# A change to a kernel

A Trainium2 kernel in raw Bass. Each change is traced through the code before it is run; then its result is given, and at the end why.

## The inputs

From the reference program:

~~~python
kernel_name = 'mk_gnn_ffn_d2_gnn_r32_637e79'
~~~

The reference program's inputs, by name, type and shape:

~~~text
x: float32 [3125, 256]
src: int32 [53125]
dst: int32 [53125]
L0_gnn_W: float32 [256, 256]
L0_gnn_att_src: float32 [4, 64]
L0_gnn_att_dst: float32 [4, 64]
L0_gnn_bias: float32 [256]
L0_ffn_W_gat: float32 [256, 16]
L0_ffn_att_src: float32 [4, 4]
L0_ffn_att_dst: float32 [4, 4]
L0_ffn_b_gat: float32 [16]
L0_ffn_ln_gamma: float32 [16]
L0_ffn_ln_beta: float32 [16]
L0_ffn_W1: float32 [4, 256, 512]
L0_ffn_b1: float32 [4, 512]
L0_ffn_W2: float32 [4, 512, 256]
L0_ffn_b2: float32 [4, 256]
L0_ffn_edge_index: int32 [2, 32768]
L1_gnn_W_in: float32 [256, 256]
L1_gnn_b_in: float32 [256]
L1_gnn_W_agg: float32 [3, 256, 256]
L1_gnn_W_self: float32 [3, 256, 256]
L1_gnn_b_hid: float32 [3, 256]
L1_gnn_W_out: float32 [256, 256]
L1_gnn_b_out: float32 [256]
L1_ffn_router_w: float32 [8, 256]
L1_ffn_w1: float32 [8, 256, 256]
L1_ffn_b1: float32 [8, 256]
L1_ffn_w2: float32 [8, 256, 256]
L1_ffn_b2: float32 [8, 256]
~~~

## The kernel

This version passes the check below. Parts that the changes do not touch are left out, as marked.

~~~python
import numpy as np
import concourse.bass as bass
from concourse import mybir
from contextlib import ExitStack, contextmanager
FP32 = mybir.dt.float32
F32R = mybir.dt.float32r
FP16 = mybir.dt.float16
BF16 = mybir.dt.bfloat16
I32 = mybir.dt.int32
ALU = mybir.AluOpType
ACT = mybir.ActivationFunctionType
AX = mybir.AxisListType.X
# ... lines 13 to 16 left out
HEADS = 4
# ... lines 18 to 20 left out
C2 = E2 // 128
# ... lines 22 to 28 left out
CHUNKS = 7
# ... lines 30 to 34 left out
W1, W2 = 512, 256
# ... lines 36 to 44 left out
SLOT = 5 * 500
# ... lines 46 to 54 left out
class Chain:
    def __init__(self, eng, sem):
        self.eng, self.sem, self.base, self.k = eng, sem, 0, 0
    def __call__(self, ins):
        self.need(self.mark(ins))
    def mark(self, ins):
        ins.then_inc(self.sem, 1)
        self.k += 1
        return self.k
    def need(self, k):
        self.eng.wait_ge(self.sem, self.base + k)
    @contextmanager
    def loop(self, turns, per):
        base, k = self.base, self.k
        with self.eng.Fori(0, turns) as i:
            self.base, self.k = base + (i * per + k), 0
            yield i
            assert self.k == per, (self.k, per)
        self.base, self.k = base, k + turns * per
def build_model(nc, x, src, dst, gat_W, gat_as, gat_ad, gat_b, rt_W, rt_as, rt_ad, rt_b, rt_gamma, rt_beta,
                f0_W1, f0_b1, f0_W2, f0_b2, rt_edges, gn_Win, gn_bin, gn_Wagg, gn_Wself, gn_bhid, gn_Wout,
                gn_bout, f1_router, f1_W1, f1_b1, f1_W2, f1_b2, out):
    ctx = ExitStack()
    with ctx:
        def sb(name, shape, dt=FP32):
            return ctx.enter_context(nc.sbuf_tensor(name, shape, dt))
        def shared(name, floats, *groups):
            def bytes_of(sh, dt):
                return -(-(2 if dt in (FP16, BF16) else 4) * int(np.prod(sh[1:])) // 32) * 32
            size = -(-4 * floats // 32) * 32
            with nc.sbuf_tensor(name, [128, size // 4], FP32) as first:
                pass
            out = [first]
            for n, group in enumerate(groups):
                stack = ctx if n == len(groups) - 1 else ExitStack()
                out.append([stack.enter_context(nc.sbuf_tensor(k, sh, dt)) for k, sh, dt in group])
                rest = size - sum(bytes_of(sh, dt) for _, sh, dt in group)
                assert rest >= 0, (name, n, rest)
# ... lines 93 to 112 left out
        X = RA[0:P, RA0 // 2:RA0 // 2 + T * D].rearrange("p (t d) -> p t d", d=D)
# ... lines 114 to 117 left out
        at = 0
        def below(n):
            nonlocal at
            at += n
            assert at <= RA0 // 2
            return RA[:, at - n:at]
        s16 = below(3 * T * 16)[0:P].rearrange("p (k t c) -> p k t c", k=3, t=T)
        at = 0
# ... lines 126 to 128 left out
        VR, (V,), (_, FW, ring2, V2, V2a, tab2, onehot2, onehot2f, virt2, virt2s), (_, _, gates0_T, b2_0), (XT, *piece, Z_lo, Wagg), (XT_hi, FW1, W1_hi, W1_lo, hh1_all, b2_1) = shared(
# ... lines 130 to 139 left out
        AM, (am, a32), (am2, RT), (hh_all,), (Z_hi,), (XT_lo,) = shared(
            "AM", 6500,
# ... lines 142 to 146 left out
        SC, (_, onehot1), (row1, Eh, EA, O, XC), (row2, R0, R1), (RD, scaled), (gates1_T,), (_, xn_s, xT_s) = shared(
# ... lines 148 to 159 left out
        idx2 = sb("idx2", [128, 2, 128], I32)
        val2 = sb("val2", [128, 2, 128], FP16)
# ... lines 162 to 168 left out
        ident = sb("ident", [128, 128])
# ... lines 170 to 172 left out
        before = sb("before", [128, 128])
# ... lines 174 to 176 left out
        const = sb("const", [128, 16])
        bits_i = sb("bits_i", [128, 8], I32)
        turn_sign = sb("turn_sign", [128, 8])
# ... lines 180 to 184 left out
        group2 = sb("group2", [128, 32])
        needed1 = sb("needed1", [128, 8], I32)
        needed2 = sb("needed2", [128, 8], I32)
# ... lines 188 to 190 left out
        event2 = sb("event2", [128, 32])
# ... lines 192 to 201 left out
        def carver(big):
            at = 0
            def take(n, dt=FP32):
                nonlocal at
                n += n % 2
                at += n
                assert at <= big.shape[1], at
                part = big[:, at - n:at]
                return part if dt == FP32 else part.bitcast(dt)
            return take
        take = carver(VR)
        zsrc = take(ZW)
        e_src, e_dst = take(C1, I32), take(C1, I32)
        pos_i = take(W1, I32)
        junk = take(T * D)[0:P].rearrange("p (t d) -> p t d", d=D)
        W264 = take(2 * 264)[:, 0:2 * 264].rearrange("p (k n) -> p k n", k=2)
# ... lines 218 to 227 stand in the diff
            s["t"] = [take(W) for _ in range(8)]
# ... lines 229 to 234 stand in the diff
        product = [take(J * HEADS * 65)[0:P, 0:J * HEADS * 65].rearrange("p (t h c) -> p t h c", t=J, h=HEADS) for _ in range(2)]
        e_src2, e_dst2 = take(W2, I32), take(W2, I32)
        rows_T = take(P)[0:HEADS * T, 0:P]
        virt = SC[0:32, 4136 + T * 32:4136 + T * 32 + HEADS * 260 + HEADS]
        F = SC[0:P, 4050:4050 + T * 40].rearrange("p (t h c) -> p t h c", h=HEADS, c=10)
        A_all = SC[0:P, 5100:5100 + T * 20].rearrange("p (t c) -> p t c", c=20)
# ... lines 241 to 249 stand in the diff
        hh1 = hh1_all[:, :].rearrange("p (u m n) -> p u m n", u=2, m=2)
        hidden = (hh, hh1)
        gates_T = (gates0_T, gates1_T)
# ... lines 253 to 256 left out
        bank = [ctx.enter_context(nc.psum_tensor(f"bank{k}", [128, 512], FP32)) for k in range(8)]
        ld_x = sem("ld_x")
        ld_gat = sem("ld_gat")
        ld_edges = sem("ld_edges")
        ld_edges2 = sem("ld_edges2")
# ... lines 262 to 274 left out
        dve_chain = sem("dve_chain")
# ... lines 276 to 280 left out
        NORM = [{k: sem(f"{k}_{i}") for k in names} for i, names in enumerate((("tr", "xT", "h", "hev"), ("xn", "tr", "xT", "h", "hev"), ("xn", "tr", "xT"), ("xn", "tr", "xT", "h", "hev")))]
# ... lines 282 to 285 left out
        asked = sem("asked")
        turned = sem("turned")
# ... lines 288 to 296 left out
        virt_ev = sem("virt_ev")
# ... lines 298 to 300 left out
        cells2_rdy = sem("cells2_rdy")
# ... lines 302 to 370 left out
        assert NZ1 * 2 * 128 * ZW == ACELLS and NZP * 128 * 1750 == PCELLS
# ... lines 372 to 389 left out
        def _(sp):
            def spread(to, of, landed):
                sp.dma_start(to[0:SPREAD], of[0:SPREAD]).then_inc(landed, 16)
                sp.dma_start(to[SPREAD:P], of[SPREAD:P]).then_inc(landed, 16)
            wk = "(k p) n -> p k n"
            sp.wait_ge(idx_mem, 2)
# ... lines 396 to 408 stand in the diff
            sp.dma_start(zeros, zsrc).then_inc(z_row, 16)
            sp.dma_start(W16[:, :, :], rt_W.rearrange(wk, p=128)).then_inc(ld_rt, 16)
            for k, a in enumerate((rt_as, rt_ad)):
                sp.dma_start(row16[:, k, :], a.rearrange("h c -> (h c)").partition_broadcast(P)).then_inc(ld_rt, 16)
            for k, a in enumerate((rt_b, rt_gamma, rt_beta)):
# ... lines 414 to 429 left out
            sp.wait_ge(virt_ev, HEADS + 1)
# ... lines 431 to 468 left out
            def zero_counts(a, b):
                cz = counts[0:PCELLS, 0].rearrange("(k p n) -> k p n", p=128, n=1750)
                for k in range(a, b):
# ... lines 472 to 478 stand in the diff
            for m in range(3):
                load_row(m)
# ... lines 481 to 514 left out
            sp.wait_ge(virt_ev, HEADS + 3)
# ... lines 516 to 528 left out
            def load_group2(c, i):
# ... lines 530 to 535 left out
                to = ring2[:, q % 6 * SLOT:q % 6 * SLOT + SLOT].rearrange("p (s n) -> p s n", s=5)
                sp.dma_start(to[:, :, 0:n], chunk_of(cells2, c)[:, 5 * i:5 * i + 5, 0:n]).then_inc(ld_a[q % 6], 16)
            def arrived2(c):
                sp.wait_ge(landed2, sp.value_load(needed2[0:1, c:c + 1], min_val=1, max_val=128))
# ... lines 540 to 570 left out
            sp.sem_inc(gn_mm, 1)
# ... lines 572 to 586 left out
        def _(pool):
# ... lines 588 to 590 left out
            pool.memset(ident[:, :], 0.0).then_inc(consts, 1)
# ... lines 592 to 597 left out
            pool.affine_select(out=ident[:, :], in_=ident[:, :], compare_op=ALU.not_equal, fill=1.0, base=0,
                               pattern=[[-1, 128]], channel_multiplier=1).then_inc(consts, 1)
            pool.affine_select(out=lower[:, :], in_=ones[:, :], compare_op=ALU.is_gt, fill=0.0, base=0,
                               pattern=[[-1, 128]], channel_multiplier=1).then_inc(consts, 1)
            pool.affine_select(out=tie[:, :, :], in_=tie[:, :, :], compare_op=ALU.is_gt, fill=0.0, base=0,
                               pattern=[[1, 8], [-1, 8]], channel_multiplier=0).then_inc(consts, 1)
            pool.affine_select(out=before[:, :], in_=before[:, :], compare_op=ALU.not_equal, fill=1.0, base=1,
                               pattern=[[-1, 128]], channel_multiplier=1).then_inc(consts, 1)
            pool.affine_select(out=behind[:, :], in_=behind[:, :], compare_op=ALU.not_equal, fill=1.0, base=-1,
# ... lines 607 to 610 left out
            pool.iota(pos_i, pattern=[[1, W1]], base=0, channel_multiplier=W1).then_inc(consts, 1)
            for to, rows, first in ((idx1, 4 * ROWS1, ACELLS), (idx2, 2 * 128, ACELLS), (idxp, 4 * ROWS1, PCELLS)):
                pool.iota(to[:, :, :].rearrange("p a r -> p (a r)"), pattern=[[128, rows]], base=first + 1, channel_multiplier=1).then_inc(consts, 1)
            pool.wait_ge(ld_gat, 64)
            parts = watt.rearrange("p k (h c) -> p k h c", c=64)
            for k, row in enumerate((row_as, row_ad)):
                pool.tensor_tensor(watt, W264[:, :, 0:D], row.unsqueeze(1).to_broadcast([128, 2, D]), ALU.mult).then_inc(att_steps, 1)
                pool.wait_ge(att_steps, 7 * k + 1)
                for i in range(5):
                    half = 32 >> i
                    pool.tensor_tensor(parts[:, :, :, 0:half], parts[:, :, :, 0:half], parts[:, :, :, half:2 * half], ALU.add).then_inc(att_steps, 1)
                    pool.wait_ge(att_steps, 7 * k + 2 + i)
                pool.tensor_tensor(W264[:, :, D + HEADS * k:D + HEADS * k + HEADS], parts[:, :, :, 0], parts[:, :, :, 1], ALU.add).then_inc(att_steps, 1)
                pool.wait_ge(att_steps, 7 * k + 7)
            pool.sem_inc(att_rdy, 1)
            def scatter(cells, at, number, done):
                pool.indirect_dma_start(
                    out=cells, out_offset=bass.IndirectOffsetOnAxis(ap=at, axis=0),
                    in_=number, in_offset=None).then_inc(done, 16)
            def settled(done, n, r, landed):
                pool.wait_ge(done[r % 3], 16 * n * (r // 3 + 1))
                pool.sem_inc(landed, 1)
# ... lines 633 to 642 left out
            pool.wait_ge(cells2_rdy, 1)
            for r in range(128):
                for a in range(2):
                    scatter(cells2, idx2[:, a, r:r + 1], val2[:, a, r:r + 1], sc2[r % 3])
# ... lines 647 to 662 left out
            pool.sem_inc(x_lo, 2)
# ... lines 664 to 674 left out
        def _(pe):
            mm = pe.matmul
            pe.wait_ge(consts, 15)
            def turn(n, of, W, by):
                pe.wait_ge(asked, n)
# ... lines 680 to 688 stand in the diff
                for n in range(a, b):
                    pe.wait_ge(mean0, n + 1)
                    if n >= 2:
                        pe.wait_ge(NORM[0]["xT"], n - 1)
                    for k in range(2):
                        last = pe.transpose(bank[n % 2][:, k * P:(k + 1) * P], X[:, n, k * 128:(k + 1) * 128], ident[0:P, 0:P])
                    last.then_inc(NORM[0]["tr"], 1)
                    if n:
                        first_product(n - 1)
                    if n == T - 1:
                        first_product(n)
# ... lines 700 to 706 left out
            def edges_of(n, s, W):
                pe.wait_ge(asked, n)
                mm(bank[4][:, 0:1], before[:, :], s["keys"][:, W:W + 1], start=True, stop=True)
                mm(bank[4][:, 1:2], behind[:, :], s["keys"][:, 1:2], start=True, stop=True).then_inc(turned, 1)
            def over_all(n, to, of):
                pe.wait_ge(asked, n)
                mm(to, ones[:, :], of, start=True, stop=True).then_inc(turned, 1)
            def turn_two(n, of, W):
                pe.wait_ge(asked, n)
                for k, t in enumerate(of):
                    for a in range(W // 128):
# ... lines 718 to 736 stand in the diff
            over_all(n + 3, bank[4][:, 0:8], scr128[1][:, 0:8])
            turn_two(n + 4, (s["t"][0], s["t"][1]), W1)
            over_all(n + 5, bank[4][:, 0:32], scr128[0][:, 0:32])
            turn_two(n + 6, (s["t"][0], s["t"][1]), W1)
# ... lines 741 to 746 stand in the diff
                    if h < HEADS:
                        last = mm(bank[h][0:32, 0:260], onehot1[0:P, t, :], V[0:P, t, h, :], start=t == 0, stop=t == T - 1)
# ... lines 749 to 766 stand in the diff
                s, n = order_of(c)[i], tiles_of(c)
                pe.wait_ge(cv_rdy, k + 1)
# ... lines 769 to 784 left out
            for m in range(CHUNKS * HEADS):
# ... lines 786 to 793 left out
                assert not rest
            def tiles(i, product=None, done=None):
                s = NORM[i]
                pe.sem_inc(s["tr"], 5)
                if product:
                    pe.sem_inc(s["h"], 2)
                with pe.Fori(0, G) as g:
                    def turn(j):
                        n = g * J + j
                        pe.wait_ge(s["xn"], n + 1)
                        pe.wait_ge(s["xT"], free(n, j))
                        for k in range(2):
                            last = pe.transpose(bank[j % 2][:, k * P:(k + 1) * P], xn_s[:, j, k * 128:(k + 1) * 128], ident[0:P, 0:P])
                        last.then_inc(s["tr"], 1)
# ... lines 808 to 812 left out
                    for j in range(J):
                        turn(j)
# ... lines 815 to 818 left out
            def with_weights(w, width):
                def product(j):
                    for k in range(2):
                        last = mm(bank[2 + j % 2][0:P, 0:width], xT_s[:, j % 2, k, :], w[:, k, :], start=k == 0, stop=k == 1)
                    return last
# ... lines 824 to 830 stand in the diff
            for t in range(T):
                last = mm(bank[7][0:16, 0:128], onehot2[0:P, t, :], V2[0:P, t, :, :].rearrange("p h c -> p (h c)"), start=t == 0, stop=t == T - 1)
# ... lines 833 to 839 left out
            def turn_back(c):
                n = tiles_of(c)
                pe.wait_ge(r_ev, 2 * c + 2)
                for d in range(n):
# ... lines 844 to 846 left out
                    pe.transpose(bank[4 + k % 2][0:P, 0:128], R0[:, d * P:(d + 1) * P], ident[:, :])
                    pe.transpose(bank[4 + k % 2][0:P, 128:192], R1[:, d * P:(d + 1) * P], ident[0:64, 0:64]).then_inc(r_tr, 1)
# ... lines 849 to 865 left out
            def experts(i, n_e, n_m, products, w2):
                s = EX[i]
                for t in range(T):
                    last = pe.transpose(bank[t // 4][0:n_e, (t % 4) * P:(t % 4 + 1) * P], gates[:, t, 0:n_e], ident[0:P, 0:P])
# ... lines 870 to 878 left out
                with pe.Fori(0, G) as g:
                    def up(e):
                        for m in range(n_m):
# ... lines 882 to 884 left out
                            for lo, width, bk in ((0, 3 * P, a), (3 * P, 2 * P, a + 1)):
                                width += width % 2
                                terms = [(w, x, k) for w, x in products for k in range(2)]
                                for n, (w, x, k) in enumerate(terms):
# ... lines 889 to 925 left out
            pe.sem_inc(pc_free, KQ - 1)
            pe.sem_inc(ag_mm, 1)
# ... lines 928 to 931 left out
            with pe.Fori(0, 3) as l:
# ... lines 933 to 940 left out
                pe.sem_inc(pe_steps, 1)
                with pe.Fori(0, NG) as g:
# ... lines 943 to 954 left out
                    pe.sem_inc(pe_steps, 1)
# ... lines 956 to 978 left out
                    FW1[:, 4096:8192].rearrange("p (e k n) -> p e k n", e=8, k=2))
        @block.scalar
# ... lines 981 to 986 stand in the diff
            for n in range(T):
                last = fn(junk[:, n, :], X[:, n, :], ACT.Copy, accum_out=ln[:, 0, n:n + 1])
# ... lines 989 to 1020 left out
            def tiles(i, wide=None, store=None, also=None):
                s = NORM[i]
                act.sem_inc(s["xT"], 2)
                if store:
                    act.sem_inc(s["hev"], 2)
                with act.Fori(0, G) as g:
                    def copy(j):
# ... lines 1028 to 1034 left out
                        if wide:
                            last = fn(wide(n), got, ACT.Copy)
# ... lines 1037 to 1039 left out
                    def take(j):
                        n = g * J + j
                        act.wait_ge(s["h"], n + 3)
                        store(j, n).then_inc(s["hev"], 1)
                    for j in range(J):
                        copy(j)
                        if store and j:
                            take(j - 1)
                    if store:
                        take(J - 1)
# ... lines 1050 to 1064 left out
            for h in range(HEADS):
                fn(virt[0:32, 260 * h:260 * h + 260], bank[h][0:32, 0:260], ACT.Copy).then_inc(virt_ev, 1)
            fn(virt[0:32, 1040:1044], bank[4][0:32, 0:HEADS], ACT.Copy).then_inc(virt_ev, 1)
# ... lines 1068 to 1118 left out
            tiles(1, wide=lambda n: tmajor[:, :, n, :],
# ... lines 1120 to 1126 left out
            fn(virt2[:, 128:192], bank[5][0:16, 0:64], ACT.Copy).then_inc(virt_ev, 1)
            act.wait_ge(virt_mm, HEADS + 3)
            fn(virt2s[:, :], bank[4][0:16, 0:HEADS], ACT.Copy).then_inc(virt_ev, 1)
# ... lines 1130 to 1146 left out
            def experts(i, n_e, n_m):
# ... lines 1148 to 1152 left out
                act.sem_inc(s["act"], 2)
# ... lines 1154 to 1172 left out
            tiles(2, wide=lambda n: tmajor[:, :, n, :])
            act.wait_ge(ld_gn, LD_GN)
            act.sem_inc(in_ev, 1)
# ... lines 1176 to 1180 left out
            for c in range(CHUNKS):
                if c:
                    act.wait_ge(deg_mm, c)
                for d in range(tiles_of(c)):
                    last = fn(diagt[:, d, :], ident[0:P, 0:P], ACT.Copy, scale=rdeg[:, TILES * c + d:TILES * c + d + 1])
                last.then_inc(deg_dg, 1)
            act.sem_inc(gn_rel, 1)
# ... lines 1188 to 1198 left out
            tiles(3, wide=lambda n: tmajor_hi[:, :, n, :], also=x_lo,
# ... lines 1200 to 1202 left out
            act.wait_ge(ld_f1, LD_F1)
            experts(1, 8, 2)
        @block.vector
# ... lines 1206 to 1223 stand in the diff
                step(ts(a, a, -ROUND, None, ALU.add))
            def node(n, p):
                step(ts(p, n, -12.0, 1.0 / T, ALU.add, ALU.mult))
                step(ts(p, p, ROUND, None, ALU.add))
                step(ts(p, p, -ROUND, None, ALU.add))
            def keys_of(s, source, target, C, to):
                n, p, m, q, c = (s["t"][k][:, 0:C] for k in range(5))
                dve.tensor_copy(n, source)
                step(dve.tensor_copy(m, target))
                ts(p, n, -12.0, 1.0 / T, ALU.add, ALU.mult)
                step(ts(q, m, -12.0, 1.0 / T, ALU.add, ALU.mult))
                ts(p, p, ROUND, None, ALU.add)
                step(ts(q, q, ROUND, None, ALU.add))
                ts(p, p, -ROUND, None, ALU.add)
                step(ts(q, q, -ROUND, None, ALU.add))
                stt(n, p, -24.9921875, n, ALU.mult, ALU.add)
                step(stt(m, q, -float(T), m, ALU.mult, ALU.add))
                step(ts(c, m, -1.5, 1.0 / TILES, ALU.add, ALU.mult))
                step(ts(c, c, ROUND, None, ALU.add))
                step(ts(c, c, -ROUND, None, ALU.add))
                step(stt(m, m, float(P), q, ALU.mult, ALU.add))
                step(stt(m, c, float(CS - TILES * P), m, ALU.mult, ALU.add))
                step(stt(to, n, 65536.0, m, ALU.mult, ALU.add))
# ... lines 1247 to 1295 stand in the diff
                    ts(bits_i[:, q:q + 1], consts_i[:, 0:1], q, 1, ALU.logical_shift_right, ALU.bitwise_and)
                ts(consts_i[:, 1:2], consts_i[:, 0:1], 2, None, ALU.logical_shift_right)
                step(ts(consts_i[:, 2:3], consts_i[:, 0:1], 3, None, ALU.logical_shift_right))
                dve.tensor_copy(turn_sign[:, :], bits_i[:, :])
                step(dve.tensor_copy(const[:, 0:3], consts_i[:, 0:3]))
                step(ts(ends[:, :], turn_sign[:, :], -2.0, 1.0, ALU.mult, ALU.add))
                dve.tensor_copy(turn_sign[:, 0:1], ends[:, 0:1])
                tt(turn_sign[:, 1:7], ends[:, 0:6], ends[:, 1:7], ALU.mult)
                step(dve.tensor_copy(turn_sign[:, 7:8], ends[:, 6:7]))
                for q in range(1, 8):
                    last = ts(turns[q - 1], ident[:, :], turn_sign[:, q:q + 1], None, ALU.mult)
                step(last)
            def numbers():
                c = lambda k: const[:, k:k + 1]
                ts(ends[:, :], ends_i[:, :], float(CS), None, ALU.mult)
                dve.tensor_copy(slot_row[:, :], slots_i[:, :])
                dve.tensor_copy(ident16[:, :], ident[:, :])
                dve.tensor_copy(sort1["pos"], pos_i)
# ... lines 1314 to 1316 left out
                step(ts(c(8), c(0), -float(W2), None, ALU.mult))
                tt(c(4), c(4), c(3), ALU.add)
                step(ts(c(9), c(8), 2.0, None, ALU.mult))
                step(ts(group1[:, :], sort1["pos"][:, 0:32], c(9), None, ALU.add))
                ts(group2[:, :], group1[:, :], c(2), None, ALU.is_equal)
                step(ts(group1[:, :], group1[:, :], c(1), None, ALU.is_equal))
                for r in sort1["run"]:
# ... lines 1324 to 1329 stand in the diff
            def factors_in(n):
                dve.wait_ge(top_mm, 2 * n + 2)
                top = cast([P, T, HEADS], bank[5][0:P, 0:HEADS], 1)
                tt(heads(2), heads(0), top, ALU.subtract)
# ... lines 1334 to 1347 stand in the diff
                    step(tt(ln[:, 4, :], ln[:, 4, :], ln[:, 3, :], ALU.add))
                    ts(hb[:, :, :, 64], cast([P, T, HEADS], ln[:, 4, :], 2), 0.5, None, ALU.mult)
                    step(dve.reciprocal(ln[:, 6, :], ln[:, 4, :]))
                    step(ts(ln[:, 5, :], ln[:, 6, :], 2.0, None, ALU.mult))
# ... lines 1352 to 1363 stand in the diff
                    dve.wait_ge(f_out, 1)
                    ts(heads(8), heads(7), -1.0, None, ALU.mult)
                    step(tt(heads(3), heads(5), cast([P, T, HEADS], ln[:, 5, :], 2), ALU.mult))
                    step(tt(heads(2), heads(3), heads(4), ALU.mult))
# ... lines 1368 to 1374 stand in the diff
                step(ts(ch, hi, -(CROWS - 1) / 2, 1.0 / CROWS, ALU.add, ALU.mult))
                step(ts(ch, ch, ROUND, None, ALU.add))
                step(ts(ch, ch, -ROUND, None, ALU.add))
                step(stt(row_of, ch, -float(CROWS), hi, ALU.mult, ALU.add))
                answered()
                tt(s["keys"][:, 0:1], bank[4][:, 0:1], ident[:, 0:1], ALU.subtract)
                step(tt(s["keys"][:, W + 1:W + 2], bank[4][:, 1:2], ident[:, 127:128], ALU.subtract))
                step(tt(s["differs"], s["keys"][:, 1:W + 2], s["keys"][:, 0:W + 1], ALU.not_equal))
                of, to = s["run"]
                step(tt(of[:, W // 2:], pos, s["differs"][:, 0:W], ALU.mult))
                d = 1
                while d < W:
                    step(tt(to[:, W // 2:], of[:, W // 2:], of[:, W // 2 - d:W // 2 - d + W], ALU.max))
                    of, to, d = to, of, 2 * d
                run = of[:, W // 2:]
                ask(ts(scr[0], ident[:, :], run[:, W - 1:W], None, ALU.mult))
                ask(ts(scr[1][:, 0:8], ends[:, :], s["keys"][:, 1:2], None, ALU.is_gt))
                answered()
                earlier = s["t"][0][:, 0:128]
                step(tt(earlier, bank[5][:, 0:128], lower[:, :], ALU.mult))
                step(dve.tensor_reduce(s["carry"][:, 0:1], earlier, AX, ALU.max))
                answered()
                ts(needed, bank[4][:, 0:8], 1.0, None, ALU.max)
                cnt, fl, rem, ev, end = s["a"], s["b"], s["ta"], s["tb"], s["t"][6]
                step(stt(cnt, run, s["carry"][:, 0:1], pos, ALU.max, ALU.subtract))
# ... lines 1400 to 1406 left out
                stt(end, K, float(ACELLS), s["differs"][:, 1:W + 1], ALU.is_lt, ALU.mult)
                step(stt(ev, K, float(ACELLS), fl, ALU.is_lt, ALU.mult))
                tt(fl, end, ev, ALU.is_gt)
# ... lines 1410 to 1412 left out
                ask(tt(s["t"][0], fl, rem, ALU.add))
                step(stt(ev, row_of, 1.0, ev, ALU.add, ALU.mult))
                step(dve.tensor_reduce(s["carry"][:, 0:1], ev, AX, ALU.max))
                ask(ts(scr[0][:, 0:32], group, s["carry"][:, 0:1], None, ALU.mult))
                answered()
                placed(s, W, idx, val, rows)
            def placed(s, W, idx, val, rows):
                dve.wait_ge(consts, 18)
                a = W // 128
                cell, number = (bank[6 + k][:, 0:W].rearrange("p (a r) -> p a r", r=128)[:, :, 0:rows] for k in range(2))
                none = s["b"].rearrange("p (a r) -> p a r", r=128)[:, :, 0:rows]
                step(stt(none, cell, 0.0, idx, ALU.is_equal, ALU.mult))
                stt(idx, cell, -1.0, none, ALU.add, ALU.add)
                step(dve.tensor_copy(val, number))
# ... lines 1427 to 1434 stand in the diff
            K, (hi, ch, row_of, col), end, cnt = s["keys"][:, 1:W1 + 1], (s["t"][k] for k in (2, 3, 4, 5)), s["t"][6], s["a"]
            f = s["t"][7]
# ... lines 1437 to 1448 left out
            tt(f, cnt, end, ALU.mult)
            answered()
            step(tt(onehot1[0:P], cast([P, T, 32], bank[4][0:P, 0:32], 1), cast([P, T, 32], slot_row[0:P, :], 2), ALU.is_equal))
            ask(stt(s["t"][0], col, 1.0, end, ALU.add, ALU.mult))
# ... lines 1453 to 1464 stand in the diff
            def product_of(g, k):
                tiles = slice(g * J, g * J + J)
# ... lines 1467 to 1473 left out
            for g in range(G):
                product_of(g, 1)
                last = step.mark(remainder(g, 0))
                if g + 1 < G:
                    step.need(last)
                    product_of(g + 1, 0)
                last = remainder(g, 1)
                if g + 1 < G:
# ... lines 1482 to 1498 stand in the diff
                        dve.wait_ge(ld_a[(5 * c + i) % 6], 16 * uses(5 * c + i))
                else:
# ... lines 1501 to 1517 left out
            def output(m):
# ... lines 1519 to 1536 left out
                rows = XC[:, :, :] if c < CHUNKS - 1 else X[:, T - 1:T, :]
                to = rows[:, :, 64 * h:64 * h + 64]
                last = stt(to, got, 0.0, to, ALU.max, ALU.add)
# ... lines 1540 to 1543 left out
                for d in range(n):
                    last = dve.bn_stats(stats[:, TILES * c + d, :], rows[:, d, :])
# ... lines 1546 to 1605 left out
            dve.tensor_tensor(onehot2[0:P], cast([P, T, SLOTS2], event2[0:P, 0:SLOTS2], 1), slots, ALU.is_equal)
            dve.tensor_tensor(onehot2f[0:P], cast([P, T, SLOTS2], event2[0:P, 0:SLOTS2], 1), slots, ALU.is_equal)
            dve.wait_ge(NORM[1]["hev"], T + 2)
            dve.wait_ge(ld_rt, 16 * 6)
            for k in range(2):
                step(tt(s16[:, 1, :, :], s16[:, 0, :, :], cast([P, T, 16], row16[:, k, :], 1), ALU.mult))
# ... lines 1612 to 1617 stand in the diff
            own2 = tab2[:, :, 0:20].rearrange("p t (h c) -> p t h c", c=5)
            dve.tensor_copy(own2[:, :, :, 4], heads(5))
# ... lines 1620 to 1694 left out
            dve.sem_inc(gate_rdy, 1)
            def experts(i, n_e):
                s = EX[i]
                dve.sem_inc(s["acc"], 2)
                dve.sem_inc(s["added"], 2)
# ... lines 1700 to 1717 left out
            dve.sem_inc(f0_done, 1)
# ... lines 1719 to 1727 left out
            dve.sem_inc(rdeg_rdy, 1)
            dve.sem_inc(gn_sum, 1)
            dve.sem_inc(ag_read, 1)
            dve.sem_inc(z_ev, 2)
            with step.loop(3, NG) as l:
# ... lines 1733 to 1735 left out
                with step.loop(NG, 1) as g:
# ... lines 1737 to 1743 left out
                    dve.sem_inc(ag_read, 1)
# ... lines 1745 to 1748 left out
            dve.sem_inc(o_acc, 2)
# ... lines 1750 to 1780 left out
            dve.sem_inc(gate1_rdy, 1)
            experts(1, 8)
            dve.sem_inc(all_done, 1)
# ... lines 1784 to 1806 left out
~~~

## The check

Each version is built for the chip and then run in the instruction-level simulator with its race detector on. The run must end, and the outputs must be finite and agree with the reference within bounds. A version can fail by a data race, a semaphore race, a deadlock, NaN or inf, wrong values, a read of memory that it has not written, or a refusal by the build. The simulator fills memory that was never written with NaN and refuses most reads of bytes that still belong to an earlier tile.

## Change 1, to the kernel above

~~~diff
--- before.py
+++ after.py
@@ -218,10 +218,17 @@
         row_as, row_ad, watt = take(D), take(D), take(2 * D).rearrange("p (k n) -> p k n", k=2)
         xT_0 = take(2 * 2 * P).rearrange("p (s k n) -> p s k n", s=2, k=2)
         asd = take(T * 8)[0:P].rearrange("p (t c) -> p t c", c=8)
-        def sorting(take, W):
+        def sorting(take, W, wide=None):
             names = ("a", "b", "ta", "tb")
             s = {k: take(W) for k in names}
             s["keys"] = take(W + 2)
+            s["half"] = take(W // 2)
+            if wide:
+                s["run"] = [r[:, 0:W // 2 + W] for r in wide["run"]]
+                s["differs"] = wide["differs"][:, 0:W + 1]
+                s["t"] = [t[:, 0:W] for t in wide["t"]]
+                s["carry"] = wide["carry"]
+                return s
             s["run"] = [take(W // 2 + W) for _ in range(2)]
             s["pos"] = take(W)
             s["differs"] = take(W + 1)[:, 0:W + 1]
@@ -229,6 +236,7 @@
             s["carry"] = take(2)
             return s
         sort1 = sorting(take, W1)
+        sort2 = sorting(take, W2, sort1)
         scr128 = [take(128) for _ in range(2)]
         take = carver(SC)
         turns = [take(128) for _ in range(7)]
@@ -241,9 +249,6 @@
         rows_T2 = SC[0:HEADS * T, 5100:5100 + P]
         rows2_of = SC[0:P, 5400:5400 + HEADS * T]
         hb = AM[0:P, 0:T * 260].rearrange("p (t h c) -> p t h c", h=HEADS, c=65)
-        take = carver(AM)
-        sort2 = sorting(take, W2)
-        scr128_2 = [take(128) for _ in range(2)]
         pos2 = RA[:, 4000:4000 + W2]
         xt_flat = XT[:, :, :].rearrange("p k n -> p (k n)")
         hh = hh_all[:, :].rearrange("p (u m n) -> p u m n", u=2, m=4)
@@ -396,13 +401,14 @@
             for e, a in ((e_src, src), (e_dst, dst)):
                 sp.dma_start(e[0:127, 0:C1], a[0:127 * C1].rearrange("(p c) -> p c", c=C1)).then_inc(ld_edges, 16)
                 sp.dma_start(e[127:128, 0:E1 - 127 * C1], a[127 * C1:E1].rearrange("(o c) -> o c", o=1)).then_inc(ld_edges, 16)
+            for k, e in enumerate((e_src2, e_dst2)):
+                sp.dma_start(e, rt_edges[k, :].rearrange("(p c) -> p c", c=C2)).then_inc(ld_edges2, 16)
             sp.dma_start(W264[:, :, 0:D], gat_W.rearrange(wk, p=128)).then_inc(ld_gat, 16)
             sp.dma_start(row_as, gat_as.rearrange("h c -> (h c)").partition_broadcast(128)).then_inc(ld_gat, 16)
             sp.dma_start(row_ad, gat_ad.rearrange("h c -> (h c)").partition_broadcast(128)).then_inc(ld_gat, 16)
             sp.dma_start(row_b[:, :], gat_b.partition_broadcast(P)).then_inc(ld_gat, 16)
-            for k, e in enumerate((e_src2, e_dst2)):
-                sp.dma_start(e, rt_edges[k, :].rearrange("(p c) -> p c", c=C2)).then_inc(ld_edges2, 16)
             sp.wait_ge(idx_mem, 3)
+            sp.wait_ge(ld_x, 32)
             cells_z = [c[0:ACELLS, 0].rearrange("(k p n) -> k p n", p=128, n=2 * ZW) for c in (cells1, cells2)]
             for k in range(NZ1):
                 sp.dma_start(cells_z[0][k], zsrc.bitcast(FP16)).then_inc(z_cells1, 16)
@@ -472,7 +478,6 @@
                     sp.dma_start(cz[k], zeros[:, 0:1750]).then_inc(z_counts, 16)
             sp.wait_ge(v_rdy, 1)
             sp.wait_ge(cells1_rdy, 1)
-            sp.wait_ge(cells2_rdy, 1)
             sp.wait_ge(ld_virt, 64)
             sp.wait_ge(rows_st, 16)
             load_xc(0)
@@ -680,9 +685,10 @@
                 for a in range(W // 128):
                     last = mm(bank[6 + n % 2][:, a * 128:(a + 1) * 128], of[:, a * 128:(a + 1) * 128], by, start=True, stop=True)
                 last.then_inc(turned, 1)
-            def top(n):
+            def top_columns(n):
                 pe.wait_ge(top_in, 2 * n + 1)
                 pe.transpose(bank[4][0:HEADS, 0:P], amax[:, 0, :], ident[0:P, 0:P]).then_inc(top_mm, 1)
+            def top_rows(n):
                 pe.wait_ge(top_in, 2 * n + 2)
                 mm(bank[5][0:P, 0:HEADS], ones[0:HEADS, 0:P], amax[0:HEADS, 1, :], start=True, stop=True).then_inc(top_mm, 1)
             def first_tiles(a, b):
@@ -718,19 +724,28 @@
                         last = mm(bank[6 + k][:, a * 128:(a + 1) * 128], t[:, a * 128:(a + 1) * 128], ident[:, :], start=True, stop=True)
                 last.then_inc(turned, 1)
             pe.wait_ge(att_rdy, 1)
-            n = 0
-            parts = {1: (0, 16), 2: (16, 20), 3: (20, 25)}
+            first_tiles(0, 16)
+            turn(1, sort2["a"], W2, turns[0])
+            n = 1
             for q in range(1, 8):
-                if q in parts:
-                    first_tiles(*parts[q])
-                turn(n + 1, sort1["a"], W1, turns[q - 1])
+                turn(n + 1, sort2["ta"], W2, ident[:, :])
+                turn(n + 2, sort1["a"], W1, turns[q - 1])
+                if q == 4:
+                    top_rows(0)
                 if q == 5:
-                    top(0)
-                if q == 6:
                     pe.wait_ge(rows_in, 1)
                     pe.transpose(bank[3][0:HEADS * T, 0:P], product[0][:, 0:2, :, :].rearrange("p t h c -> p (t h c)")[:, 0:HEADS * T], ident[0:P, 0:P]).then_inc(rows_mm, 1)
-                turn(n + 2, sort1["ta"], W1, ident[:, :])
-                n += 2
+                turn(n + 3, sort1["ta"], W1, ident[:, :])
+                n += 3
+                if q < 7:
+                    turn(n + 1, sort2["a"], W2, turns[q])
+                    n += 1
+                if q == 1:
+                    first_tiles(16, 20)
+                if q == 2:
+                    first_tiles(20, 25)
+                if q == 3:
+                    top_columns(0)
             s = sort1
             edges_of(n + 1, s, W1)
             over_all(n + 2, bank[5][:, 0:128], scr128[0])
@@ -741,6 +756,12 @@
             pe.wait_ge(asked, n + 7)
             pe.transpose(bank[5][0:1, 0:128], largest[:, 0:1], ident[:, :]).then_inc(turned, 1)
             n += 7
+            s = sort2
+            edges_of(n + 1, s, W2)
+            over_all(n + 2, bank[5][:, 0:128], scr128[0])
+            over_all(n + 3, bank[4][:, 0:8], scr128[1][:, 0:8])
+            turn_two(n + 4, (s["t"][0], s["t"][1]), W2)
+            over_all(n + 5, bank[4][:, 0:32], scr128[0][:, 0:32])
             pe.wait_ge(v_rdy, 1)
             for h in range(HEADS + 1):
                 for t in range(T):
@@ -749,18 +770,6 @@
                     else:
                         last = mm(bank[h][0:32, 0:HEADS], onehot1[0:P, t, :].bitcast(FP32), below_s[0:P, t, :], start=t == 0, stop=t == T - 1)
                 last.then_inc(virt_mm, 1)
-            for q in range(1, 8):
-                turn(n + 1, sort2["a"], W2, turns[q - 1])
-                turn(n + 2, sort2["ta"], W2, ident[:, :])
-                n += 2
-            s = sort2
-            pe.wait_ge(virt_ev, HEADS + 1)
-            edges_of(n + 1, s, W2)
-            over_all(n + 2, bank[5][:, 0:128], scr128_2[0])
-            over_all(n + 3, bank[4][:, 0:8], scr128_2[1][:, 0:8])
-            turn_two(n + 4, (s["t"][0], s["t"][1]), W2)
-            over_all(n + 5, bank[4][:, 0:32], scr128_2[0][:, 0:32])
-            n += 5
             pe.wait_ge(ld_virt, 64)
             def x_step(r, i):
                 c, k = r // 2, 25 * r + i
@@ -824,7 +833,8 @@
                 return product
             pe.wait_ge(ld_rt, 16 * 6)
             tiles(1, with_weights(W16, 16))
-            top(1)
+            top_columns(1)
+            top_rows(1)
             pe.wait_ge(rows_in, 2)
             pe.transpose(bank[6][0:HEADS * T, 0:P], rows2_of, ident[0:P, 0:P]).then_inc(rows_mm, 1)
             pe.wait_ge(virt2_in, 1)
@@ -981,6 +991,8 @@
         def _(act):
             fn = act.activation
             in_x = x.rearrange("(p t) d -> p t d", t=T)
+            act.wait_ge(ld_edges, 64)
+            act.wait_ge(ld_edges2, 32)
             for a, b in ((0, SPREAD), (SPREAD, P)):
                 act.dma_start(X[a:b], in_x[a:b]).then_inc(ld_x, 16)
             act.wait_ge(ld_x, 32)
@@ -1206,18 +1218,19 @@
         def _(dve):
             step = Chain(dve, dve_chain)
             tt, ts, stt = dve.tensor_tensor, dve.tensor_scalar, dve.scalar_tensor_tensor
-            served = 0
+            requests = served = 0
             def cast(shape, a, axis):
                 return a.unsqueeze(axis).to_broadcast(shape)
             def heads(k):
                 return small[:, k, :, :]
             def ask(ins):
+                nonlocal requests
+                requests += 1
                 ins.then_inc(asked, 1)
             def answered():
                 nonlocal served
                 served += 1
                 dve.wait_ge(turned, served)
-                return served
             def whole(a, shift, scale):
                 step(ts(a, a, shift, scale, ALU.add, ALU.mult))
                 step(ts(a, a, ROUND, None, ALU.add))
@@ -1247,49 +1260,57 @@
             def pairs(a, j):
                 v = a.rearrange("p (g two j) -> p g two j", two=2, j=j)
                 return v[:, :, 0, :], v[:, :, 1, :]
-            def compare(to, of, j, done, half=None):
+            def compare(s, to, of, j, half=None):
+                if s["mark"]:
+                    step.need(s["mark"])
                 (low, high), (a, b) = pairs(to, j), pairs(of, j)
                 if half is not None:
                     half = half.rearrange("p (g j) -> p g j", j=j)
                     step(dve.tensor_copy(half, a))
                     a = half
                 tt(low, a, b, ALU.min)
-                done(tt(high, a, b, ALU.max))
-            def first_run(s, W, LW, at):
-                def flip(a, k):
-                    if k < LW:
-                        size = 4 << (k - 1)
-                        v = a.rearrange("p (g c) -> p g c", c=size)
-                        v = v[:, :, 2:4] if k == 1 else v[:, :, size // 4:3 * size // 4]
-                        step(ts(v, v, -1.0, None, ALU.mult))
-                    else:
-                        ts(a[:, 0:W // 2], a[:, 0:W // 2], turn_sign[:, 0:1], None, ALU.mult)
-                        step(ts(a[:, W // 2:W], a[:, W // 2:W], turn_sign[:, 0:1], -1.0, ALU.mult, ALU.mult))
-                for k in range(1, LW + 1):
-                    if k == LW and W == W1:
-                        signs()
-                    flip(s[at], k)
-                    for j in range(k - 1, -1, -1):
-                        to = "a" if at == "b" else "b"
-                        compare(s[to], s[at], 1 << j, ask if k == LW and j == 0 else step)
-                        at = to
-                assert at == "a"
-            def turned_runs(s, W, LW, fill):
-                for q in range(1, 8):
-                    fill(q, 0)
-                    of = bank[6 + answered() % 2][:, 0:W]
-                    for i in range(q):
-                        to = s["ta" if (q - 1 - i) % 2 == 0 else "tb"]
-                        compare(to, of, 1 << (q - 1 - i), ask if i == q - 1 else step, None if i else s["t"][5][:, 0:W // 2])
-                        of = to
-                    fill(q, 1)
-                    of = bank[6 + answered() % 2][:, 0:W]
-                    for i in range(LW):
-                        to = s["a" if (LW - 1 - i) % 2 == 0 else "b"]
-                        if q == 7 and i == LW - 1:
-                            to = s["keys"][:, 1:W + 1]
-                        compare(to, of, 1 << (LW - 1 - i), ask if i == LW - 1 else step, None if i else s["t"][5][:, 0:W // 2])
-                        of = to
+                return tt(high, a, b, ALU.max)
+            def kept(s, ins):
+                s["mark"] = step.mark(ins)
+            def wanted(s, ins):
+                nonlocal requests
+                requests += 1
+                ins.then_inc(asked, 1)
+                s["mark"], s["request"] = None, requests
+            def turned_to(s, W):
+                dve.wait_ge(turned, s["request"])
+                return bank[6 + s["request"] % 2][:, 0:W]
+            def flip(s, W, LW, k):
+                a = s[s["at"]]
+                if s["mark"]:
+                    step.need(s["mark"])
+                if k < LW:
+                    size = 4 << (k - 1)
+                    v = a.rearrange("p (g c) -> p g c", c=size)
+                    v = v[:, :, 2:4] if k == 1 else v[:, :, size // 4:3 * size // 4]
+                    kept(s, ts(v, v, -1.0, None, ALU.mult))
+                else:
+                    ts(a[:, 0:W // 2], a[:, 0:W // 2], turn_sign[:, 0:1], None, ALU.mult)
+                    kept(s, ts(a[:, W // 2:W], a[:, W // 2:W], turn_sign[:, 0:1], -1.0, ALU.mult, ALU.mult))
+            def first_rows(s, j, last=False):
+                to = "a" if s["at"] == "b" else "b"
+                (wanted if last else kept)(s, compare(s, s[to], s[s["at"]], 1 << j))
+                s["at"] = to
+            def columns(s, W, q, i):
+                of = s["ta" if (q - i) % 2 == 0 else "tb"] if i else turned_to(s, W)
+                to = s["ta" if (q - 1 - i) % 2 == 0 else "tb"]
+                (wanted if i == q - 1 else kept)(s, compare(s, to, of, 1 << (q - 1 - i), None if i else s["half"]))
+            def rows(s, W, LW, q, i):
+                of = s["a" if (LW - i) % 2 == 0 else "b"] if i else turned_to(s, W)
+                to = s["a" if (LW - 1 - i) % 2 == 0 else "b"]
+                end = i == LW - 1
+                if end and q == 7:
+                    to = s["keys"][:, 1:W + 1]
+                ins = compare(s, to, of, 1 << (LW - 1 - i), None if i else s["half"])
+                if end and q < 7:
+                    wanted(s, ins)
+                else:
+                    kept(s, ins)
             def signs():
                 dve.wait_ge(consts, 15)
                 for q in range(8):
@@ -1324,6 +1345,7 @@
                     dve.memset(r[:, 0:W1 // 2], 0.0)
             def top_in_of(n):
                 dve.tensor_reduce(amax[:, 0, :], heads(0).rearrange("p t h -> p h t"), AX, ALU.max).then_inc(top_in, 1)
+            def top_over(n):
                 dve.wait_ge(top_mm, 2 * n + 1)
                 step(dve.tensor_reduce(lone[0:HEADS, 0:1], bank[4][0:HEADS, 0:P], AX, ALU.max))
                 ts(amax[0:HEADS, 1, :], ident[0:HEADS, 0:HEADS], lone[0:HEADS, 0:1], None, ALU.mult).then_inc(top_in, 1)
@@ -1334,14 +1356,14 @@
                 step(tt(heads(3), heads(1), top, ALU.add))
                 step(ts(heads(8), heads(3), 0.0, None, ALU.max))
                 ts(heads(3), heads(3), 0.0, None, ALU.min).then_inc(f_in, 1)
-            def fill1(q, half):
+            def beside(q, half):
                 at = (q, half)
-                if at == (1, 0):
+                if at == (1, 1):
                     numbers()
-                if at == (4, 0):
+                if at == (3, 1):
                     dve.wait_ge(squares0, 1)
                     ts(ln[:, 2, :], ln[:, 2, :], 1.0 / D, 1e-5, ALU.mult, ALU.add).then_inc(ln_var, 1)
-                if at == (4, 1):
+                if at == (4, 0):
                     dve.wait_ge(ln_std, 1)
                     step(dve.reciprocal(ln[:, 4, :], ln[:, 3, :]))
                     step(tt(ln[:, 4, :], ln[:, 4, :], ln[:, 2, :], ALU.mult))
@@ -1352,12 +1374,13 @@
                     dve.wait_ge(NORM[0]["hev"], T)
                     tt(heads(0), asd[:, :, 0:HEADS], cast([P, T, HEADS], ln[:, 5, :], 2), ALU.mult)
                     step(tt(heads(1), asd[:, :, HEADS:8], cast([P, T, HEADS], ln[:, 5, :], 2), ALU.mult))
-                if at == (5, 0):
                     ts(below_s[0:P], heads(0), -1.0, None, ALU.mult)
                     top_in_of(0)
+                if at == (4, 1):
+                    top_over(0)
+                if at == (5, 0):
+                    factors_in(0)
                 if at == (5, 1):
-                    factors_in(0)
-                if at == (6, 0):
                     flat = product[0].rearrange("p t h c -> p (t h c)")[:, 0:HEADS * T].rearrange("p (h t) -> p h t", h=HEADS)
                     dve.tensor_copy(flat, heads(1).rearrange("p t h -> p h t")).then_inc(rows_in, 1)
                 if at == (6, 1):
@@ -1368,7 +1391,10 @@
             def counted(s, W, pos, row, group, scr, idx, val, rows, needed, virtual):
                 K = s["keys"][:, 1:W + 1]
                 hi, ch, row_of, col = (s["t"][k] for k in (2, 3, 4, 5))
-                dve.wait_ge(asked, served + 1)
+                nonlocal requests
+                step.need(s["mark"])
+                dve.sem_inc(asked, 1)
+                requests += 1
                 step(ts(hi, K, -249.0, 1.0 / 512, ALU.add, ALU.mult))
                 step(ts(hi, hi, ROUND, None, ALU.add))
                 step(ts(hi, hi, -ROUND, None, ALU.add))
@@ -1427,8 +1453,37 @@
             dve.wait_ge(ld_edges, 64)
             keys_of(sort1, e_src, e_dst, C1, sort1["b"][:, 0:C1])
             step(dve.memset(sort1["b"][:, C1:W1], PAD))
-            first_run(sort1, W1, 9, "b")
-            turned_runs(sort1, W1, 9, fill1)
+            dve.wait_ge(ld_edges2, 32)
+            keys_of(sort2, e_src2, e_dst2, W2, sort2["a"])
+            for s, at in ((sort1, "b"), (sort2, "a")):
+                s["at"], s["mark"] = at, None
+            for k in range(1, 9):
+                if k == 8:
+                    signs()
+                flip(sort1, W1, 9, k)
+                flip(sort2, W2, 8, k)
+                for j in range(k - 1, -1, -1):
+                    first_rows(sort1, j)
+                    first_rows(sort2, j, k == 8 and j == 0)
+            flip(sort1, W1, 9, 9)
+            for q in range(1, 8):
+                beside(q, 0)
+                for i in range(9):
+                    if 2 <= i < 2 + q:
+                        columns(sort2, W2, q, i - 2)
+                    if q == 1:
+                        first_rows(sort1, 8 - i, i == 8)
+                    else:
+                        rows(sort1, W1, 9, q - 1, i)
+                beside(q, 1)
+                late = min(3, 8 - q)
+                for i in range(8):
+                    if late <= i < late + q:
+                        columns(sort1, W1, q, i - late)
+                    rows(sort2, W2, 8, q, i)
+            for i in range(9):
+                rows(sort1, W1, 9, 7, i)
+            served = requests
             counted(sort1, W1, sort1["pos"], None, group1[:, :], scr128, idx1[:, :, :], val1[:, :, :], ROWS1, needed1[:, :], const[:, 4:5])
             dve.sem_inc(cells1_rdy, 2)
             s = sort1
@@ -1453,12 +1508,16 @@
             ask(dve.tensor_reduce(largest[:, 0:1], f, AX, ALU.max))
             step(dve.tensor_reduce(extra[:, :], onehot1[0:P].bitcast(FP32), AX, ALU.add))
             step(ts(extra[:, :], extra[:, :], float(CAP), None, ALU.mult))
-            ts(pos2, s["pos"][:, 0:W2], const[:, 8:9], None, ALU.add)
+            step(ts(pos2, s["pos"][:, 0:W2], const[:, 8:9], None, ALU.add))
             answered()
             placed(s, W1, idxp[:, :, :], valp[:, :, :], ROWS1)
             dve.sem_inc(counts_rdy, 1)
             answered()
             step(dve.tensor_reduce(flag[0:1, 0:1], bank[5][0:1, 0:128], AX, ALU.max))
+            counted(sort2, W2, pos2, None, group2[:, :], scr128, idx2[:, :, :], val2[:, :, :], 128, needed2[:, :], const[:, 5:6])
+            dve.sem_inc(cells2_rdy, 1)
+            answered()
+            step(dve.tensor_copy(event2[:, :], bank[4][:, 0:32]))
             dve.sem_inc(scratch_free, 1)
             dve.wait_ge(z_cells1, 16 * NZ1)
             dve.wait_ge(z_row, 16)
@@ -1482,17 +1541,6 @@
                     step(last)
                 else:
                     last.then_inc(v_rdy, 1)
-            s = sort2
-            for r in s["run"]:
-                dve.memset(r[:, 0:W2 // 2], 0.0)
-            dve.wait_ge(ld_edges2, 32)
-            keys_of(s, e_src2, e_dst2, W2, s["a"])
-            first_run(s, W2, 8, "a")
-            turned_runs(s, W2, 8, lambda q, half: None)
-            counted(s, W2, pos2, None, group2[:, :], scr128_2, idx2[:, :, :], val2[:, :, :], 128, needed2[:, :], const[:, 5:6])
-            answered()
-            step(dve.tensor_copy(event2[:, :], bank[4][:, 0:32]))
-            dve.sem_inc(cells2_rdy, 2)
             def diagonal(c):
                 if c < CHUNKS - 1:
                     for i in sorted({order_of(c).index(TILES * c + d) // 5 for d in range(TILES)}):
@@ -1612,6 +1660,7 @@
                 step(dve.tensor_reduce(heads(k), s16[:, 1, :, :].rearrange("p t (h c) -> p t h c", c=4), AX, ALU.add))
             ts(below_s[0:P], heads(0), -1.0, None, ALU.mult)
             top_in_of(1)
+            top_over(1)
             dve.tensor_copy(rows2_of.rearrange("p (h t) -> p h t", h=HEADS), heads(1).rearrange("p t h -> p h t")).then_inc(rows_in, 1)
             factors_in(1)
             dve.wait_ge(f_out, 2)
~~~

### Trace

1. Hunks in order.
- `sorting` gains `half`, and a `wide` form sharing `run`, `differs`, `t`, `carry`.
- `sort2` moves from AM to VR. `scr128_2` goes.
- SP: edge-2 loads move earlier; a `ld_x` 32 wait is added; the `cells2_rdy` wait goes.
- PE: `top` is split; the turn sequence interleaves both sorts on banks 6/7; the sort2 tail follows sort1's; the `virt_ev` wait goes.
- ACT: waits `ld_edges` 64 and `ld_edges2` 32 before loading X.
- DVE: `requests`, marks, `first_rows`/`columns`/`rows`, `beside`; `counted` does its own `sem_inc(asked,1)`; sort2 is counted before V; `cells2_rdy` gets 1.

2. Space. VR grows by 256 (sort1 half) and by 4*256+258+128 = 1410 for sort2, so 1666 floats. VR's size is in left-out lines, so the `assert at <= big.shape[1]` total cannot be formed. AM loses its carve.

3. Start-up: can SP and ACT wait on each other? SP issues four `ld_edges` DMAs (64) and two `ld_edges2` (32), then the gat loads, and only then waits `ld_x`. ACT needs exactly 64 and 32, then issues two X loads (32). SP's earlier `idx_mem` waits have incrementers in left-out lines, but ACT's body begins with the new waits and shows no `idx_mem` increment ahead of them. No cycle in the printed code. Pool's `ld_gat` 64 is issued before SP blocks.

4. Request numbers. DVE, k=8, j=0: sort2 asks 1. It began in "a" and took 36 compares, so it ends in "a"; PE has `turn(1, sort2["a"], W2, turns[0])`. Sort1 began in "b", 36+9 = 45 compares, ends in "a".
q=1, first half: `columns(sort2)` at i=2 waits turned 1, reads bank 7, asks 2. Sort1 asks 3 at i=8. Second half: sort2 rows wait 2 (bank 6); sort1 column at i=3 waits 3 (bank 7) and asks 4; sort2 rows ask 5 at i=7. PE: 2 sort2 ta, 3 sort1 a, 4 sort1 ta, 5 sort2 a with `turns[1]`. Match.
q=4: on entry n=13; sort2 columns i=2..5 ask 14, sort1 rows(3) ask 15, sort1 columns i=3..6 ask 16, sort2 rows ask 17. PE gives 14, 15, 16, 17.
q=7: entry n=25. Sort2 columns occupy i=2..8, so 26 is asked at i=8 just before sort1's 27. `late`=1, sort1 columns i=1..7, asks 28. No 29 from rows. PE ends at n=28.

5. Is a bank rewritten before it is read? Turn n+2 uses turn n's bank. Request 3 follows the read of 1 (i=8 against i=2); 4 follows the read of 2 (second half i=0); 5 follows the read of 3 at i=`late`; 6 follows the read of 4 at first-half i=0; 7 follows the read of 5 at i=2. At q=7, 28 is asked at i=7 after 26 was read at i=0. The asking instruction is later in DVE's FIFO, and the compares between carry chain waits. No bank conflict. Each compare has one PSUM input, since `half` holds the other.

6. Does leaving `step` lose a same-engine dependency? The Trainium skill (VectorE page) says DRAIN does not make a read-after-write safe. `kept` records the max's chain value and `compare` or `flip` calls `step.need(s["mark"])` first, covering the preceding min by FIFO. After `wanted`, mark is None; the next access waits `turned` for that request, which PE increments only after `asked`. Overwriting "a": sort1 rows(q) start after columns(q) waited for the turn that read "a". Overwriting "ta": columns(q+1) follow rows(q), which waited for that turn. `half` is rewritten only after its old compare is covered. The two sorts use disjoint a, b, ta, tb, keys and half, so interleaving adds no alias.
Parity: columns i reads `(q-i)%2`, which i-1 wrote as `q-1-(i-1)`; rows likewise with LW.

7. Signs. `signs()` runs at k=8 before both flips; sort2 needs `turn_sign` column 0 then, sort1 at k=9. `step(last)` finishes `turns` before request 1. `numbers()` at (1,1) writes pos, groups and run padding, none used by the ongoing compares in the printed lines.

8. Side work on PE and DVE: can it lock? `first_tiles` covers 0-16, 16-20 (after turn 5), 20-25 at the end of q=2. DVE (3,1) waits `squares0`, (4,0) waits `ln_std` and `hev` T; PE has issued all tiles by then. (4,0) increments `top_in` to 1; `top_columns(0)` stands at the end of q=3, with turn 13 before it already requested. (4,1) waits `top_mm` 1, raises `top_in` to 2; PE's `top_rows(0)` follows turns 14 and 15, both asked in the first half. (5,0) waits `top_mm` 2. `rows_in` comes at (5,1); PE waits there after 18 and 19, and the second half of q=5 needs only those until it asks 20. Bank 3 is free since `hev` reached T. No cycle.

9. Counting. `served = requests` gives 28. `counted` needs the keys mark, then `sem_inc` makes `asked` 29. This is a sequencer increment, which the PSUM page warns is no completion signal, but `step.need(s["mark"])` precedes it and covers both halves of keys. Sort1 asks 30, 31, 32, 33, then 34, 35; PE numbers the same seven 29-35. Sort2: 36 by `sem_inc`, 37-40; PE 36-40. `answered()` inside uses 36-39, the one before `event2` uses 40.

10. Shared scratch in sort2's count. Sort2's `run` slice is columns 0-383; it reads padding 0-127 at d=128. Sort1 zeroed 0-255 and writes only from 256, so zeros remain: initialised and correct. `differs` needs 257 columns, keys 258: both exist. Reuse of `t[0]`, `t[1]` follows answer 34; bank 5 follows the stepped `flag` read; banks 6/7 follow `placed`, bank 4 the stepped onehot read. `scr128[0]` was consumed at 33. `pos2` is now stepped. Sort2 lacks "pos", but `pos2` is passed.

11. Overlays. V shares VR from its start; `product_of` comes after sort2's last access. `e_src2` and `e_dst2` sit in SC after turns and product (floats 3496-4008), below F at 4050, and are read early. SP's removed `cells2_rdy` wait protected SC and `turns` before `load_xc(0)`; `sp.wait_ge(v_rdy, 1)` remains, and `v_rdy` is incremented after all of sort2. `cells2_rdy` 1 satisfies the visible Pool wait of 1. Whether Pool waits for the zeroing of `cells2` is in left-out lines.

12. Removed `virt_ev` wait on PE: it guarded bank 4 before sort2's edges. Those edges now precede the virtual matmuls, and the `event2` read of bank 4 precedes `v_rdy`. Afterwards `ld_virt` 64 stays on PE, while SP waits `virt_ev` HEADS+1 in order to store virt.

13. Weighing: no fault found in the printed lines. The riskiest access is the alternating reuse of banks 6/7 with two requests in flight, closed by the i=`late` and i=2 offsets and by `dve.wait_ge(turned, s["request"])`. The remaining doubts are VR's capacity and unseen waits. The forecast is a pass.

Verdict before the run: it passes the check (chance of passing: 80 in 100).

### Result

The version passed the check. It also gave the right result on a Trainium2 chip.

## Why change 1 passed

A near version failed with a data race:

~~~text
RaceCondition: Single-core race (core 0)
READ(VR) without proper synchronization with prior op WRITE(VR) which is DVE instruction #259, but this READ is only synchronized with DVE instructions through #258.
Prior Instruction I-16284 : DVE TensorTensor wait:S[dve_chain]>=131 out=[dt.float32@VR_set+21266:[[26000, 128], [128, 2], [1, 64]]] in=[dt.float32@VR_set+21266:[[26000, 128], [128, 2], [1, 64]], dt.float32@VR_set+21330:[[26000, 128], [128, 2], [1, 64]]] op=AluOpType.min 
[cut]
~~~

From that version to this one:

~~~diff
--- before.py
+++ after.py
@@ -1298,9 +1298,9 @@
                 s["at"] = to
             def columns(s, W, q, i):
-                of = s["tb" if (q - i) % 2 == 0 else "ta"] if i else turned_to(s, W)
+                of = s["ta" if (q - i) % 2 == 0 else "tb"] if i else turned_to(s, W)
                 to = s["ta" if (q - 1 - i) % 2 == 0 else "tb"]
                 (wanted if i == q - 1 else kept)(s, compare(s, to, of, 1 << (q - 1 - i), None if i else s["half"]))
             def rows(s, W, LW, q, i):
-                of = s["b" if (LW - i) % 2 == 0 else "a"] if i else turned_to(s, W)
+                of = s["a" if (LW - i) % 2 == 0 else "b"] if i else turned_to(s, W)
                 to = s["a" if (LW - 1 - i) % 2 == 0 else "b"]
                 end = i == LW - 1
~~~

The easiest place to break is the buffer choice in `columns` and `rows`, which are now called one compare at a time and must recompute source and destination from `q` and `i`. In `compare`, the `min` is issued and the `max` follows with no wait between them. That is safe only if `low` and the source do not share bytes. `of = s["a" if (LW - i) % 2 == 0 else "b"]` names the buffer that step i-1 wrote, and `to` names the other.

The near version read `s["b" if (LW - i) % 2 == 0 else "a"]`, which equals `to` for every i > 0, except in the last compare of q = 7, where `to` is `keys`. The message shows this: a `min` whose output and first input both start at `VR_set+21266`, second input 64 floats on, over 2 groups of 128. That is W = 256 with j = 64, so likely `rows(sort2, ..., q=1, i=1)`: source and destination are both "a", while i=0 wrote "b". The reader is cut; it is likely the `max` right behind, which rereads what `min` #259 writes while synchronized only through #258. `step.need(s["mark"])` covers only earlier compares. `columns` had the same flaw for i > 0.

The deciding rule comes from the message; the VectorE page agrees that DRAIN does not make a same-engine read-after-write safe.

The trace in hindsight. The forecast was right. Step 6 decided it, with "Parity: columns i reads `(q-i)%2`, which i-1 wrote". That is exactly the choice the near version got wrong, though step 13 ranked the reuse of banks 6/7 as riskier. Recounted: 36 and 45 first compares; requests 1 to 28, then 29 to 35 and 36 to 40; growth of 1410 + 256 = 1666 floats; `e_src2` and `e_dst2` at 3496 to 4008. Step 2 left VR's capacity open and step 11 left open Pool's wait for the zeroing of `cells2`; both rested on left-out lines. The pass settles the capacity, and the check found no fault in the zeroing order.

To carry over. When a ping-pong loop is split into calls that recompute their buffers from indices, check that each step's source is the previous step's destination and differs from its own destination, above all where two instructions share one source with no wait between them.
